# A change to a kernel

A Trainium2 kernel in raw Bass. Each change is traced through the code before it is run; then its result is given, and at the end why.

## The inputs

From the reference program:

~~~python
kernel_name = 'mk_seq_postln_d1_jaxref_r8_45ca34'
_drawn_inputs = setup_inputs
def setup_inputs(seed: int=0):
    np.random.seed(seed)
    _w = jnp.asarray
    def _L0_attn_setup():
        import jax, jax.numpy as jnp
        import numpy as np
        D_MODEL = 128
        NUM_HEADS = 16
        D_HEAD = D_MODEL // NUM_HEADS
        LAMBDA_INIT = 0.8
        EPS = 1e-05
        B, N = (4, 128)
        key = jax.random.key(seed)
        ks = jax.random.split(key, 10)
        w_scale = 1.0 / np.sqrt(D_MODEL)
        d2 = 2 * D_HEAD * NUM_HEADS
        return {'X': jax.random.normal(ks[0], (B, N, D_MODEL), jnp.float32), 'Wq': jax.random.normal(ks[1], (d2, D_MODEL), jnp.float32) * w_scale, 'Wk': jax.random.normal(ks[2], (d2, D_MODEL), jnp.float32) * w_scale, 'Wv': jax.random.normal(ks[3], (d2, D_MODEL), jnp.float32) * w_scale, 'Wo': jax.random.normal(ks[4], (D_MODEL, d2), jnp.float32) * w_scale, 'lq1': jax.random.normal(ks[5], (NUM_HEADS, D_HEAD), jnp.float32), 'lk1': jax.random.normal(ks[6], (NUM_HEADS, D_HEAD), jnp.float32), 'lq2': jax.random.normal(ks[7], (NUM_HEADS, D_HEAD), jnp.float32), 'lk2': jax.random.normal(ks[8], (NUM_HEADS, D_HEAD), jnp.float32), 'rms_scale': jnp.ones((2 * D_HEAD,), jnp.float32)}
    _L0_attn_in = _L0_attn_setup()
    def _L0_ffn_setup():
        import jax, jax.numpy as jnp
        import numpy as np
        key = jax.random.key(seed)
        k0, k1, k2, k3 = jax.random.split(key, 4)
        B, S, D, F, E = (8, 256, 128, 256, 8)
        x = jax.random.normal(k0, (B, S, D), dtype=jnp.float32)
        Wg = jax.random.normal(k1, (D, E), dtype=jnp.float32) * 0.02
        W1 = jax.random.normal(k2, (E, D, F), dtype=jnp.float32) * 0.02
        W2 = jax.random.normal(k3, (E, F, D), dtype=jnp.float32) * 0.02
        return {'x': x, 'Wg': Wg, 'W1': W1, 'W2': W2}
    _L0_ffn_in = _L0_ffn_setup()
    _d = {'L0_attn_X': _L0_attn_in['X'], 'L0_attn_Wq': _L0_attn_in['Wq'], 'L0_attn_Wk': _L0_attn_in['Wk'], 'L0_attn_Wv': _L0_attn_in['Wv'], 'L0_attn_Wo': _L0_attn_in['Wo'], 'L0_attn_lq1': _L0_attn_in['lq1'], 'L0_attn_lk1': _L0_attn_in['lk1'], 'L0_attn_lq2': _L0_attn_in['lq2'], 'L0_attn_lk2': _L0_attn_in['lk2'], 'L0_attn_rms_scale': _L0_attn_in['rms_scale'], 'L0_ffn_Wg': _L0_ffn_in['Wg'], 'L0_ffn_W1': _L0_ffn_in['W1'], 'L0_ffn_W2': _L0_ffn_in['W2']}
    _x0 = _d['L0_attn_X']
    _d['L0_attn_X'] = jax.random.normal(jax.random.fold_in(jax.random.key(seed), 1), (2, 1024, 128), dtype=_x0.dtype)
    del _x0
    return _d
def setup_inputs(seed=0):
    import zlib
    import numpy as np
    out = dict(_drawn_inputs(seed))
    spreads = {'L0_attn_rms_scale': (1.0, 0.2)}
    factors = {'L0_ffn_Wg': 8.0, 'L0_ffn_W1': 8.0, 'L0_ffn_W2': 8.0}
    for name, (base, spread) in spreads.items():
        noise = np.random.default_rng([zlib.crc32(name.encode()), seed]).standard_normal(out[name].shape)
        drawn = base * np.exp(spread * noise) if base else spread * noise
        out[name] = jnp.asarray(drawn.astype(out[name].dtype))
    for name, factor in factors.items():
        out[name] = (out[name] * factor).astype(out[name].dtype)
    return out
~~~

## The kernel

This version passes the check below. Parts that the changes do not touch are left out, as marked.

~~~python
from contextlib import ExitStack
import concourse.bass as bass
from concourse import mybir
ALU = mybir.AluOpType
ACT = mybir.ActivationFunctionType
AX = mybir.AxisListType
F32 = mybir.dt.float32
BF16 = mybir.dt.bfloat16
I32 = mybir.dt.int32
B, N, D = 2, 1024, 128
H, DH = 16, 8
E, F = 8, 256
T = B * N
CAP = T // E
LAMBDA_INIT, EPS = 0.8, 1e-5
SCALE = float(DH) ** -0.5
P = 128
BANK = 512
NT = N // P
TT = T // P
MAPS = 4
GB = 2 * H // MAPS
G = B * GB
ROWS = 9 * DH
SROWS = ROWS + 2
NBUF = 3
NRING = 3
NSLOT = 3
UNROLL = NBUF
MAX_FIRST, MAX_EARLY = [7, 6, 4, 5], [0, 3, 1, 2]
DIAGONALS = MAX_FIRST + MAX_EARLY
NDIAG = 4
INVERT_AFTER = 2
SHIFT_LAG = 3
COPY_STEP = 0
LATENCY, MASK_TIME, DIAG_TIME = 450, 5500, 5500
MAX_COST, EXP_COST, PRODUCT_COST = (2.5, 250), (2, 120), 4.7
PACE = 1.2
FAR = 1 << 30
LAG = 2
O_STEP = 1
def spans(lo, hi):
    out = []
    while lo < hi:
        end = min(hi, (lo // BANK + 1) * BANK)
        out.append((lo, end))
        lo = end
    return out
LOAD_INC = 7 * 16
N_SMALL = P // (2 * DH) + 9
N_QK = B * 2 * 2 * 2
N_EARLY_QK = 4
N_PROJ = N_QK + TT
PROJ_BANKS = 5
PROJ_FIRST = 9
N_BITS = 30
SEARCH = N_BITS // 2
QUADS = TT // 4
HALF_Q = QUADS // B
N_HID = E * 2 * QUADS
Y_SOON = 1
Y_BANKS = [3, 4, 0, 5, 6, 7]
def max_units(tiles):
    out = []
    for i in tiles:
        for n, (a, z) in enumerate(spans(0, P * i)):
            maps = max(1, 1 << (BANK // (z - a)).bit_length() - 1)
            out += [(i, n, c, c + min(maps, MAPS), a, z) for c in range(0, MAPS, min(maps, MAPS))]
    return out
def diagonal_unit(i):
    return (i, 2, 0, MAPS, P * i, P * (i + 1))
def has_diagonal(d, n):
    return n + (1 if d < len(MAX_FIRST) else 2) < G
def a_items(n):
    items = [("max", x) for x in max_units(MAX_FIRST)] if n + 1 < G else []
    done = len(items)
    if n + 2 < G:
        items += [("early", x) for x in max_units(MAX_EARLY)]
    if n + 1 < G:
        items.insert(min(done + SHIFT_LAG, len(items)), ("shift", None))
    return items
def b_items(step, n):
    items = [("diagonal", step)] if has_diagonal(step, n) else []
    items += [("score", (step, c, a, z)) for c in range(MAPS) for a, z in spans(P * step, N)]
    if step == O_STEP:
        items += [("out", 0), ("out", 1)]
    return items
def b_before(n, step=0):
    return sum(len(b_items(s, m)) for m in range(n) for s in range(NT)) + sum(len(b_items(s, n)) for s in range(step))
def a_before(n):
    return FIRST_A + sum(len(a_items(m)) for m in range(n))
FIRST_BATCH = [(0.3, "heads", 0), (0.35, "heads", 1), (0.4, "project", 0), (0.45, "project", 1),
# ... lines 93 to 105 left out
def pe_order(n):
    scores = [x for s in range(NT) for x in b_items(s, n)]
    maxima = a_items(n)
    first = -LAG if n else 0
    products = [(t, span) for t in range(first, NT - LAG) for span in spans(P * (t % NT), N)]
    a_done, b_done, masked = [0] * NRING, [0] * NRING, dict.fromkeys(range(-LAG, 0), MASK_TIME)
    def columns(kind, what):
        if kind in ("shift", "out", "diagonal"):
            return BANK
        return (what[-1] - what[-2]) * (what[3] - what[2] if kind in ("max", "early") else 1)
    def pe_cost(kind, what):
        return columns(kind, what) * (2 if kind in ("shift", "out") else 1)
    def reader_cost(kind, what, rate, fixed):
        return rate * columns(kind, what) + fixed
    work = sum(pe_cost(*x) for x in scores + maxima) + sum(PRODUCT_COST * (z - a) for _, (a, z) in products)
    pace = PACE * work / max(1, sum(reader_cost(*x, *MAX_COST) for x in maxima + [x for x in scores if x[0] == "diagonal"]))
    order, vector, now, due = [], [], 0, 0
    drained = None if n else 0
    copied = n == 0
    while scores or maxima or products:
        t_a = max(now, a_done[-NRING] + LATENCY) if maxima else FAR
        t_b = max(now, b_done[-NRING] + LATENCY) if scores else FAR
        if not copied and drained is not None and COPY_STEP in masked:
# ... lines 129 to 153 left out
        elif pick == "b":
            x = scores.pop(0)
            now += pe_cost(*x)
            b_done.append(max(now + LATENCY, b_done[-1]) + reader_cost(*x, *EXP_COST))
            order.append(("b", *x))
            if x[0] == "diagonal":
                due += reader_cost(*x, *MAX_COST) * pace
                vector.append((b_done[-1] + DIAG_TIME, *x))
            elif x[0] == "score" and (not scores or scores[0][0] != "score" or scores[0][1][0] > x[1][0]):
                masked[x[1][0]] = b_done[-1] + MASK_TIME
        else:
            t, (a, z) = products.pop(0)
            now += PRODUCT_COST * (z - a)
            order.append(("products", t, (a, z)))
            drained = now if t == -1 else drained
    vector = [x[1:] for x in sorted(vector, key=lambda x: x[0])]
    at = max((k for k, x in enumerate(vector) if x[0] == "max"), default=0)
    late = [x for x in vector[at + 1:] if x[0] == "diagonal" and x[1] < len(MAX_FIRST)]
    soon = [x for x in vector[:at] if x[0] == "diagonal" and x[1] >= len(MAX_FIRST)]
    vector = [x for x in vector[:at] if x not in soon] + late + vector[at:at + 1] + soon + [x for x in vector[at + 1:] if x not in late]
    return order, vector
N_B = b_before(1)
N_A = len(a_items(0))
FIRST_UNITS = [diagonal_unit(i) for i in MAX_FIRST + MAX_EARLY] + max_units(MAX_FIRST + MAX_EARLY)
EARLY_UNITS = [diagonal_unit(i) for i in MAX_EARLY] + max_units(MAX_EARLY)
FIRST_A = len(FIRST_UNITS) + 1 + len(EARLY_UNITS)
assert UNROLL * N_A % NRING == 0 and UNROLL * N_B % NRING == 0 and UNROLL * NT % NDIAG == 0 and UNROLL * NT % NSLOT == 0
def build(nc, X, XT, WqT, WkT, WvT, WoT, lq1, lk1, lq2, lk2, rms, Wg, W1, W2, c_ident, c_causal, c_same, c_before,
          c_weight, c_step, out):
    parts_dram = nc.dram_tensor("parts", (2, 3, G * MAPS * DH, N), BF16).ap()
    ctx = ExitStack()
    with ctx:
        def sb(name, shape, dt=F32):
            return ctx.enter_context(nc.sbuf_tensor(name, shape, dt))
        def sem(name):
            return ctx.enter_context(nc.semaphore(name))
# ... lines 190 to 195 left out
        w2 = sb("w2", [P, E, 2, D])
        ident = sb("ident", [P, P])
        identb = sb("identb", [P, P], BF16)
        causalf = sb("causalf", [P, P])
        causalb = sb("causalb", [P, P], BF16)
        same = sb("same", [P, P])
        before = sb("before", [P, P])
        lvec = sb("lvec", [P, 4, H, DH])
# ... lines 204 to 216 left out
        part_sb = [a_b[:, pa + u * 3 * BANK:pa + (u + 1) * 3 * BANK].rearrange("p (r n) -> p r n", r=3) for u in range(N_QK)]
        hT = [arena[:, e * 2 * T:(e + 1) * 2 * T].rearrange("p (f n) -> p f n", f=2) for e in range(E)]
        late_at, v_at = 6 * 2 * T, 7 * 2 * T
        rest = sb("rest", [P, NDIAG, BANK])
        v_all = arena[:, v_at:v_at + G * 2 * NT * 2 * DH].rearrange("p (g h t d) -> p g h t d", g=G, h=2, t=NT)
        oT = arena[:, late_at:late_at + N]
        o_all = sb("o_all", [P, G + 1, NT, 2, 2 * DH])
# ... lines 224 to 229 left out
        o_norm = arena[:, norm_at:norm_at + NT * MAPS * 2 * DH].rearrange("p (t c d) -> p t c d", t=NT, c=MAPS)
        rinv = sb("rinv", [P, NT, MAPS])
        o_two = sb("o_two", [P, NT, 2, 2 * DH])
        m_raw = sb("m_raw", [P, MAPS, NT, 3])
        m_neg = sb("m_neg", [P, MAPS * NT])
        m_parts = sb("m_parts", [P, 4, MAPS * NT], BF16)
        mT = sb("mT", [2 * MAPS * NT, P], BF16)
# ... lines 237 to 241 left out
        step = sb("step", [P, GB * NT * 2])
# ... lines 243 to 247 left out
        key = sb("key", [P, TT, E])
# ... lines 249 to 269 left out
        bank = [ctx.enter_context(nc.psum_tensor(f"bank{i}", [P, BANK], F32)) for i in range(8)]
        ring_a, ring_b, pv = bank[0:3], bank[3:6], bank[6:8]
        s_x = sem("s_x")
        s_x2 = sem("s_x2")
        s_masks = sem("s_masks")
        s_lam = sem("s_lam")
        s_w = sem("s_w")
        s_const = sem("s_const")
# ... lines 278 to 290 left out
        s_vgrp = sem("s_vgrp")
        s_load = [sem(f"s_load{u}") for u in range(NBUF)]
        s_afill = sem("s_afill")
        s_dmask = sem("s_dmask")
        s_dused = sem("s_dused")
        s_afree = sem("s_afree")
        s_bfill = sem("s_bfill")
        s_bfree = sem("s_bfree")
# ... lines 299 to 338 left out
        def heads_bank(q):
            return 3 if q == 3 else 0
        def project_bank(q):
            return 0 if q == 3 else 2
        def x1_bank(q):
            return q % HALF_Q + q // HALF_Q
        def logits_bank(q):
            return 2 + q // HALF_Q
        @block.sync
        def _(sp):
# ... lines 349 to 353 left out
            def store(u):
                b, half, qk, t0 = u // 8, u // 4 % 2, u // 2 % 2, u % 2 * BANK
                f0 = (2 * b + half) * P
                sp.dma_start(parts_dram[qk, :, f0:f0 + P, t0:t0 + BANK].rearrange("r p n -> p r n"),
                             part_sb[u][:, :, :]).then_inc(s_stored, 16)
# ... lines 359 to 368 left out
            def shift(n_done, buf):
                sp.wait_ge(s_afree, n_done)
                for r in range(2):
                    sp.dma_start(q_op[buf][ROWS + r:ROWS + r + 1, :, :].rearrange("a c (t q) -> a (c t) q", t=NT),
                                 mT[r * MAPS * NT:(r + 1) * MAPS * NT, :]).then_inc(s_shift, 16)
# ... lines 374 to 394 left out
            for dst, src in small:
                sp.dma_start(dst, src).then_inc(s_w, 16)
            def body(it, u, n):
                if n + 2 < G:
                    sp.wait_ge(s_bfree, it * (UNROLL * N_B) + (b_before(n) - (n - u) * N_B + NRING))
                    load(it * UNROLL + (u + 2), (u + 2) % NBUF)
                if n + 1 < G:
                    shift(it * (UNROLL * N_A) + (a_before(n) - (n - u) * N_A + a_items(n).index(("shift", None)) + 1), (u + 1) % NBUF)
            body(0, 0, 0)
            for n in range(1, G):
                body((n - 1) // UNROLL, (n - 1) % UNROLL + 1, n)
            for q in range(QUADS):
                sp.wait_ge(s_final, q + 1)
                b, n0 = q // HALF_Q, q % HALF_Q * BANK
                sp.dma_start(out[b, n0:n0 + BANK, :].rearrange("(t p) d -> p t d", p=P),
                             y[:, 4 * q:4 * q + 4, :]).then_inc(s_out, 16)
            sp.wait_ge(s_out, 16 * QUADS)
        @block.gpsimd
        def _(pool):
# ... lines 414 to 421 left out
            def block_low(k):
                pool.wait_ge(s_bmid, k + 1)
                nc.gpsimd.tensor_tensor(out=part_sb[N_EARLY_QK + k][:, 2, :], in0=block_sb[:, k % 6, :],
                                        in1=part_sb[N_EARLY_QK + k][:, 1, :], op=ALU.subtract).then_inc(s_blo, 1)
# ... lines 426 to 436 left out
            def waited(s, value):
                pool.wait_ge(s, value)
                pool.sem_inc(s_seen, 1)
            def over_sums(it, u):
                waited(s_rinv, it * UNROLL + (u + 1))
                nc.gpsimd.tensor_tensor(out=o_norm[:, :, :, :].rearrange("p t c d -> p (t c) d"),
                                        in0=o_tr[:, :, :, 0:2 * DH].rearrange("p t c d -> p (t c) d"),
                                        in1=rinv[:, :, :].rearrange("p t c -> p (t c)").unsqueeze(2).broadcast_to([P, NT * MAPS, 2 * DH]),
                                        op=ALU.mult).then_inc(s_ochain, 1)
# ... lines 446 to 453 left out
            def add_maps(it, u):
                waited(s_ochain, it * (UNROLL * 3) + (3 * u + 2))
                nc.gpsimd.tensor_tensor(out=o_all[:, bass.ds(it * UNROLL + u, 1), :, :, :].rearrange("p a t h d -> p (a t) h d"),
                                        in0=o_norm[:, :, 0:MAPS:2, :], in1=o_two[:, :, :, :], op=ALU.add).then_inc(s_ochain, 1)
            def body(it, u, n):
                nb, first = it * (UNROLL * N_B), b_before(n) - (n - u) * N_B
                for s in range(NT):
                    slot = (u * NT + s) % NSLOT
                    if has_diagonal(s, n):
                        waited(s_bfree, nb + (NRING + first + b_before(n, s) - b_before(n) + 1))
                        diagonal = rest[:, (u * NT + s) % NDIAG, :].rearrange("p (c k) -> p c k", c=MAPS)
                        nc.gpsimd.affine_select(out=diagonal, in_=diagonal, compare_op=ALU.is_ge, fill=-1.0e30, base=0,
                                                pattern=[[0, MAPS], [-1, P]], channel_multiplier=1).then_inc(s_dmask, 1)
                    waited(s_bfree, nb + (NRING + first + b_before(n, s + 1) - b_before(n)))
                    nc.gpsimd.affine_select(out=probs[slot][:, :, 0:P], in_=probs[slot][:, :, 0:P], compare_op=ALU.is_ge,
                                            fill=0.0, base=0, pattern=[[0, MAPS], [1, P]],
                                            channel_multiplier=-1).then_inc(s_mask, 1)
                    if s == O_STEP + 1:
                        over_sums(it, u)
                    if s == O_STEP + 2:
                        weigh_second(it, u)
                    if s == O_STEP + 3:
                        add_maps(it, u)
                    if s == O_STEP + 4 and n + 1 < G:
                        nxt = it * UNROLL + (u + 1)
                        nc.gpsimd.tensor_copy(v_grp[:, (u + 1) % NBUF, :, :, 0:2 * DH].rearrange("p h t d -> p (h t) d"),
                                              v_all[:, bass.ds(nxt, 1), :, :, :].rearrange("p a h t d -> p (a h t) d")).then_inc(s_vgrp, 1)
            body(0, 0, 0)
            for n in range(1, G):
                body((n - 1) // UNROLL, (n - 1) % UNROLL + 1, n)
            for stage in (over_sums, weigh_second, add_maps):
                stage(G // UNROLL, G % UNROLL)
        @block.scalar
        def _(act):
            nc.scalar.dma_start(wk[:, :], WkT).then_inc(s_x, 16)
            nc.scalar.dma_start(ident[:, :], c_ident).then_inc(s_masks, 16)
            nc.scalar.dma_start(causalf[:, :], c_causal).then_inc(s_masks, 16)
            for m, v in enumerate((lq1, lk1, lq2, lk2)):
                nc.scalar.dma_start(lvec[:, m, :, :].rearrange("p h d -> p (h d)"),
                                    v.rearrange("(a h) d -> a (h d)", a=1).partition_broadcast(P)).then_inc(s_lam, 16)
            def mid(u):
                act.wait_ge(s_rest, u + 1)
                nc.scalar.activation(part_sb[u][:, 1, :], rest[:, u % 2, :], ACT.Copy).then_inc(s_mid, 1)
            for u in range(N_EARLY_QK):
                act.wait_ge(s_proj, u + 1)
# ... lines 499 to 502 left out
            def block_mid(k):
                act.wait_ge(s_brest, k + 1)
                nc.scalar.activation(part_sb[N_EARLY_QK + k][:, 1, :], block_sb[:, k % 6, :], ACT.Copy).then_inc(s_bmid, 1)
# ... lines 506 to 527 left out
            def copy_out(it, u):
                act.wait_ge(s_pfree, it * (UNROLL * NT) + (NSLOT + (u + 1) * NT))
                for half in range(2):
                    nc.scalar.activation(oT[:, half * BANK:(half + 1) * BANK], pv[half][:, :], ACT.Copy).then_inc(s_ocopy, 1)
            def out_transposed(it, u, half, idx):
                act.wait_ge(s_bfill, it * (UNROLL * N_B) + (idx + 1))
                nc.scalar.activation(o_tr[:, 4 * half:4 * half + 4, :, :].rearrange("p t c d -> p (t c d)"), ring_b[idx % NRING][:, :],
                                     ACT.Copy).then_inc(s_bfree, 1)
            def body(it, u, n):
                nb, n8, first = it * (UNROLL * N_B), it * (UNROLL * NT), b_before(n) - (n - u) * N_B
                for s in range(NT):
                    slot = (u * NT + s) % NSLOT
                    act.wait_ge(s_pfree, n8 + (u * NT + s + 1))
                    for k, (kind, what) in enumerate(b_items(s, n)):
                        idx = first + b_before(n, s) - b_before(n) + k
                        if kind == "diagonal":
                            act.wait_ge(s_bfill, nb + (idx + 1))
                            if n or s >= NDIAG:
                                act.wait_ge(s_dused, n8 + (u * NT + s - NDIAG + 1))
                            nc.scalar.activation(rest[:, (u * NT + s) % NDIAG, :], ring_b[idx % NRING][:, :], ACT.Copy).then_inc(s_bfree, 1)
                            continue
                        if kind == "out":
                            if what == 0:
                                act.wait_ge(s_ouse, it * UNROLL + (u + 1))
                            out_transposed(it, u, what, idx)
                            continue
                        _, c, a, z = what
                        act.wait_ge(s_bfill, nb + (idx + 1))
                        nc.scalar.activation(probs[slot][:, c, a - P * s:z - P * s], ring_b[idx % NRING][:, 0:z - a],
                                             ACT.Exp, scale=SCALE).then_inc(s_bfree, 1)
                    if s == COPY_STEP and u >= 1:
                        copy_out(it, u - 1)
            body(0, 0, 0)
            for n in range(1, G):
                body((n - 1) // UNROLL, (n - 1) % UNROLL + 1, n)
            copy_out((G - 1) // UNROLL, (G - 1) % UNROLL)
            act.wait_ge(s_ouse, G + 1)
            for half in range(2):
                out_transposed(0, 0, half, b_before(G) + half)
            def exponentials(b):
                act.wait_ge(s_lgsub, b + 1)
                nc.scalar.activation(key[:, b * NT:(b + 1) * NT, :], pr[:, b * NT:(b + 1) * NT, :], ACT.Exp).then_inc(s_lgexp, 1)
# ... lines 570 to 594 left out
        def _(dve):
            nc.vector.memset(arena[64:P, 0:NBUF * nq // 2], 0.0).then_inc(s_const, 1)
            nc.vector.memset(oT[:, :], 1.0)
            nc.vector.memset(nlam[:, 0:1, :], 1.0)
            nc.vector.memset(m_parts[:, :, :], 0.0)
            nc.vector.memset(m_raw[:, :, :, :], -3.0e38).then_inc(s_const, 1)
            def low(u):
                dve.wait_ge(s_mid, u + 1)
                nc.vector.tensor_tensor(out=part_sb[u][:, 2, :], in0=rest[:, u % 2, :], in1=part_sb[u][:, 1, :],
                                        op=ALU.subtract).then_inc(s_lo, 1)
# ... lines 605 to 611 left out
                    low(u - 1)
            low(N_EARLY_QK - 1)
            dve.wait_ge(s_masks, 16 * 2)
            nc.vector.tensor_copy(identb[:, :], ident[:, :])
            nc.vector.tensor_copy(causalb[:, :], causalf[:, :]).then_inc(s_const, 1)
            dve.wait_ge(s_lam, 16 * 4)
            nc.vector.tensor_tensor(out=lprod[:, :, :, :], in0=lvec[:, 0:4:2, :, :], in1=lvec[:, 1:4:2, :, :], op=ALU.mult).then_inc(s_const, 1)
            dve.wait_ge(s_const, 4)
            nc.vector.tensor_reduce(out=lsum[:, :, :], in_=lprod[:, :, :, :], axis=AX.X, op=ALU.add).then_inc(s_const, 1)
            dve.wait_ge(s_lexp, 1)
            for b in range(B):
                nc.vector.scalar_tensor_tensor(out=nlam[:, 1 + b * GB:1 + (b + 1) * GB, :].rearrange("p g h -> p (g h)"),
                                               in0=lexp[:, 1, :], scalar=-LAMBDA_INIT, in1=lexp[:, 0, :],
                                               op0=ALU.add, op1=ALU.subtract).then_inc(s_const, 1)
            dve.wait_ge(s_const, 7)
            def take_max(unit, src):
                i, n, c0, c1, a, z = unit
                w = z - a
                return nc.vector.tensor_reduce(out=m_raw[:, c0:c1, i, n], in_=src[:, 0:(c1 - c0) * w].rearrange("p (c k) -> p c k", k=w),
                                               axis=AX.X, op=ALU.max)
            def split_max(a_done, chain, d_done=None):
                dve.wait_ge(s_afree, a_done)
                if d_done is not None:
                    dve.wait_ge(s_dused, d_done)
                nc.vector.tensor_reduce(out=m_neg[:, :], in_=m_raw[:, :, :, :].rearrange("p c t n -> p (c t) n"),
                                        axis=AX.X, op=ALU.max, negate=True).then_inc(s_mchain, 1)
                dve.wait_ge(s_mchain, chain + 1)
                nc.vector.tensor_copy(m_parts[:, 0, :], m_neg[:, :]).then_inc(s_mchain, 1)
                dve.wait_ge(s_mchain, chain + 2)
                nc.vector.tensor_tensor(out=m_parts[:, 1, :], in0=m_neg[:, :], in1=m_parts[:, 0, :],
                                        op=ALU.subtract).then_inc(s_mchain, 1)
            def copy_shift(idx, shifts):
                dve.wait_ge(s_shift, shifts)
                nc.vector.tensor_copy(mT[:, :], ring_a[idx % NRING][:, :].bitcast(BF16)[0:2 * MAPS * NT, 0:P]).then_inc(s_afree, 1)
            def invert_sums(it, u, b_done):
                dve.wait_ge(s_bfree, b_done)
                nc.vector.reciprocal(rinv[:, :, :], o_tr[:, :, :, 2 * DH]).then_inc(s_rinv, 1)
            idx = 0
            for unit in FIRST_UNITS:
                dve.wait_ge(s_afill, idx + 1)
                take_max(unit, ring_a[idx % NRING]).then_inc(s_afree, 1)
                idx += 1
            split_max(idx, 0)
            for k, unit in enumerate(EARLY_UNITS):
                if k == SHIFT_LAG:
                    dve.wait_ge(s_afill, idx + 1)
                    nc.vector.tensor_copy(mT[:, :], ring_a[idx % NRING][:, :].bitcast(BF16)[0:2 * MAPS * NT, 0:P]).then_inc(s_afree, 1)
                    idx += 1
                dve.wait_ge(s_afill, idx + 1)
                take_max(unit, ring_a[idx % NRING]).then_inc(s_afree, 1)
                idx += 1
            def body(it, u, n):
                na, n8 = it * (UNROLL * N_A), it * (UNROLL * NT)
                a = a_before(n) - (n - u) * N_A
                items = pe_order(n)[1]
                last_max = max((k for k, (kind, _) in enumerate(items) if kind == "max"), default=-1)
                outs = it * (UNROLL * N_B) + (b_before(n, O_STEP + 1) - (n - u) * N_B + NRING)
                for k, (kind, what) in enumerate(items):
                    if kind == "diagonal":
                        dve.wait_ge(s_dmask, n8 + (u * NT + what + 1))
                        take_max(diagonal_unit(DIAGONALS[what]), rest[:, (u * NT + what) % NDIAG, :]).then_inc(s_dused, 1)
                        if what == INVERT_AFTER:
                            invert_sums(it, u, outs)
                        continue
                    dve.wait_ge(s_afill, na + (a + 1))
                    if kind == "shift":
                        copy_shift(a, it * (UNROLL * 32) + 32 * (u + 1))
                    else:
                        take_max(what, ring_a[a % NRING]).then_inc(s_afree, 1)
                    a += 1
                    if k == last_max:
                        split_max(na + a, it * (UNROLL * 3) + 3 * (u + 1), n8 + (u * NT + len(MAX_FIRST)))
                if ("diagonal", INVERT_AFTER) not in items:
                    invert_sums(it, u, outs)
            body(0, 0, 0)
            for n in range(1, G - 1):
                body((n - 1) // UNROLL, (n - 1) % UNROLL + 1, n)
            chain = [0]
            def link(ins):
                chain[0] += 1
                ins.then_inc(s_dchain, 1)
                dve.wait_ge(s_dchain, chain[0])
            V = nc.vector
            def invert_root(x, n):
# ... lines 696 to 729 left out
            def quad_normalised(x, q):
                for t in range(4 * q, 4 * q + 4):
                    last = V.tensor_scalar(x[:, t, :], x[:, t, :], mv[:, t, 0:1], rstd[:, t:t + 1], ALU.subtract, ALU.mult)
                return last
# ... lines 734 to 739 left out
            def first_layernorm(b):
                invert_root(rstd[:, b * NT:(b + 1) * NT], NT)
                for q in range(b * HALF_Q, (b + 1) * HALF_Q):
                    quad_normalised(x_tok, q).then_inc(s_x1, 1)
# ... lines 744 to 781 left out
            def wide(x):
                return x.unsqueeze(2).broadcast_to([P, TT, E])
# ... lines 784 to 848 left out
        def _(pe):
            def projection(i):
                dst, last = bank[3 + i % PROJ_BANKS], i - PROJ_BANKS
                if 0 <= last < N_EARLY_QK:
                    pe.wait_ge(s_rest, last + 1)
                elif N_EARLY_QK <= last < N_QK:
                    pe.wait_ge(s_block, last - N_EARLY_QK + 1)
                elif last >= N_QK:
                    pe.wait_ge(s_vcopy, last - N_QK + 1)
                if i < N_QK:
                    b, half, w, t0 = i // 8, i // 4 % 2, (wq, wk)[i // 2 % 2], i % 2 * BANK
                    nc.tensor.matmul(dst[:, :], w[:, half * P:(half + 1) * P],
                                     xT[:, b * N + t0:b * N + t0 + BANK], start=True, stop=True).then_inc(s_proj, 1)
                else:
                    t = i - N_QK
                    nc.tensor.matmul(dst[:, 0:2 * DH * H], xT[:, t * P:(t + 1) * P], wv[:, :],
                                     start=True, stop=True).then_inc(s_vproj, 1)
            pe.wait_ge(s_x, 16 * 4)
            for i in range(PROJ_FIRST - 1):
                projection(i)
            pe.wait_ge(s_x2, 16 * 2)
            projection(PROJ_FIRST - 1)
            def max_unit(buf, unit, dst, masked=False):
                i, n, c0, c1, a, z = unit
                for c in range(c0, c1):
                    at = (c - c0) * (z - a)
                    last = nc.tensor.matmul(dst[:, at:at + z - a], q_op[buf][:, c, i * P:(i + 1) * P], k_op[buf][:, c, a:z],
                                            start=True, stop=not masked)
                    if masked:
                        last = nc.tensor.matmul(dst[:, at:at + P], identb[:, :], causalb[:, :], start=False, stop=True)
                return last
            def shift_unit(idx, chain, free):
                pe.wait_ge(s_mchain, chain)
                pe.wait_ge(s_afree, free)
                nc.tensor.transpose(ring_a[idx % NRING][:, :].bitcast(BF16)[:, 0:P],
                                    m_parts[:, :, :].rearrange("p r n -> p (r n)"), identb[:, :]).then_inc(s_afill, 1)
            def out_unit(half, idx, free):
                pe.wait_ge(s_bfree, free)
                for t in range(4):
                    last = nc.tensor.transpose(ring_b[idx % NRING][:, t * P:(t + 1) * P],
                                               oT[:, half * BANK + t * P:half * BANK + (t + 1) * P], ident[:, :])
                last.then_inc(s_bfill, 1)
# ... lines 891 to 895 left out
            for idx, (buf, unit) in enumerate(first):
                if buf is None:
                    shift_unit(idx, 3, idx - 2)
                else:
                    if idx == len(FIRST_UNITS):
                        pe.wait_ge(s_load[1], LOAD_INC)
                    if idx >= NRING:
                        pe.wait_ge(s_afree, idx - 2)
                    max_unit(buf, unit, ring_a[idx % NRING], masked=unit[1] == 2).then_inc(s_afill, 1)
                if idx % 2 and i < N_PROJ:
                    projection(i)
                    i += 1
# ... lines 908 to 944 left out
            def x1_transposed(q):
                pe.wait_ge(s_x1, q + 1)
                for t in range(4):
                    last = nc.tensor.transpose(bank[x1_bank(q)][:, t * P:(t + 1) * P], x_tok[:, 4 * q + t, :], ident[:, :])
                last.then_inc(s_x1t, 1)
# ... lines 950 to 956 left out
            def body(it, u, n):
                na, nb = it * (UNROLL * N_A), it * (UNROLL * N_B)
                a, b_idx = a_before(n) - (n - u) * N_A, b_before(n) - (n - u) * N_B
                between = list(FIRST_BATCH) if n == G - 1 else []
                pe.wait_ge(s_shift, it * (UNROLL * 32) + 32 * (u + 1))
                loaded = False
                order, _ = pe_order(n)
                for k, (where, kind, what) in enumerate(order):
                    while between and k >= between[0][0] * len(order):
                        _, name, q = between.pop(0)
                        to_logits[name](q)
                    if (kind == "early" or kind == "diagonal" and what >= len(MAX_FIRST)) and not loaded:
                        pe.wait_ge(s_load[(u + 2) % NBUF], it * LOAD_INC + ((u + 2) // NBUF + 1) * LOAD_INC)
                        loaded = True
                    if kind == "score":
                        s, c, lo, hi = what
                        pe.wait_ge(s_bfree, nb + (b_idx + 1))
                        nc.tensor.matmul(ring_b[b_idx % NRING][:, 0:hi - lo], k_op[u % NBUF][:, c, s * P:(s + 1) * P],
                                         q_op[u % NBUF][:, c, lo:hi], start=True, stop=True).then_inc(s_bfill, 1)
                        b_idx += 1
                    elif kind == "diagonal":
                        pe.wait_ge(s_bfree, nb + (b_idx + 1))
                        max_unit((u + (1 if what < len(MAX_FIRST) else 2)) % NBUF, diagonal_unit(DIAGONALS[what]),
                                 ring_b[b_idx % NRING]).then_inc(s_bfill, 1)
                        b_idx += 1
                    elif kind == "out":
                        out_unit(what, b_idx, nb + (b_idx + 1))
                        b_idx += 1
                    elif where == "products":
                        products(it, u * NT + kind, what)
                    elif kind == "shift":
                        shift_unit(a, it * (UNROLL * 3) + 3 * (u + 2), na + (a - 2))
                        a += 1
                    else:
                        pe.wait_ge(s_afree, na + (a - 2))
                        max_unit((u + (2 if kind == "early" else 1)) % NBUF, what, ring_a[a % NRING]).then_inc(s_afill, 1)
                        a += 1
            pe.sem_inc(s_pfree, NSLOT)
            body(0, 0, 0)
            for n in range(1, G):
                body((n - 1) // UNROLL, (n - 1) % UNROLL + 1, n)
            for t in range(G * NT - LAG, G * NT):
                for span in spans(P * (t % NT), N):
# ... lines 1000 to 1047 left out
_INS = ["X", "XT", "WqT", "WkT", "WvT", "WoT", "lq1", "lk1", "lq2", "lk2", "rms", "Wg", "W1", "W2",
        "c_ident", "c_causal", "c_same", "c_before", "c_weight", "c_step"]
def kernel(**inputs):
# ... lines 1051 to 1076 left out
    args = [nc.dram_tensor(n, a.shape, mybir.dt.from_np(a.dtype), kind="ExternalInput").ap() for n, a in ins.items()]
    args.append(nc.dram_tensor("out", (B, N, D), F32, kind="ExternalOutput").ap())
# ... lines 1079 to 1081 left out
~~~

## The check

Each version is built for the chip and then run in the instruction-level simulator with its race detector on. The run must end, and the outputs must be finite and agree with the reference within bounds. A version can fail by a data race, a semaphore race, a deadlock, NaN or inf, wrong values, a read of memory that it has not written, or a refusal by the build. The simulator fills memory that was never written with NaN and refuses most reads of bytes that still belong to an earlier tile.

## Change 1, to the kernel above

~~~diff
--- before.py
+++ after.py
@@ -28,12 +28,10 @@
 NSLOT = 3
 UNROLL = NBUF
 MAX_FIRST, MAX_EARLY = [7, 6, 4, 5], [0, 3, 1, 2]
-DIAGONALS = MAX_FIRST + MAX_EARLY
-NDIAG = 4
-INVERT_AFTER = 2
+INVERT_AFTER = 10
 SHIFT_LAG = 3
 COPY_STEP = 0
-LATENCY, MASK_TIME, DIAG_TIME = 450, 5500, 5500
+LATENCY, MASK_TIME = 450, 5500
 MAX_COST, EXP_COST, PRODUCT_COST = (2.5, 250), (2, 120), 4.7
 PACE = 1.2
 FAR = 1 << 30
@@ -63,14 +61,12 @@
 def max_units(tiles):
     out = []
     for i in tiles:
-        for n, (a, z) in enumerate(spans(0, P * i)):
+        for n, (a, z) in enumerate(spans(0, P * (i + 1))):
             maps = max(1, 1 << (BANK // (z - a)).bit_length() - 1)
             out += [(i, n, c, c + min(maps, MAPS), a, z) for c in range(0, MAPS, min(maps, MAPS))]
     return out
-def diagonal_unit(i):
-    return (i, 2, 0, MAPS, P * i, P * (i + 1))
-def has_diagonal(d, n):
-    return n + (1 if d < len(MAX_FIRST) else 2) < G
+def holds_diagonal(unit):
+    return unit[-1] > P * unit[0]
 def a_items(n):
     items = [("max", x) for x in max_units(MAX_FIRST)] if n + 1 < G else []
     done = len(items)
@@ -80,8 +76,7 @@
         items.insert(min(done + SHIFT_LAG, len(items)), ("shift", None))
     return items
 def b_items(step, n):
-    items = [("diagonal", step)] if has_diagonal(step, n) else []
-    items += [("score", (step, c, a, z)) for c in range(MAPS) for a, z in spans(P * step, N)]
+    items = [("score", (step, c, a, z)) for c in range(MAPS) for a, z in spans(P * step, N)]
     if step == O_STEP:
         items += [("out", 0), ("out", 1)]
     return items
@@ -110,7 +105,7 @@
     products = [(t, span) for t in range(first, NT - LAG) for span in spans(P * (t % NT), N)]
     a_done, b_done, masked = [0] * NRING, [0] * NRING, dict.fromkeys(range(-LAG, 0), MASK_TIME)
     def columns(kind, what):
-        if kind in ("shift", "out", "diagonal"):
+        if kind in ("shift", "out"):
             return BANK
         return (what[-1] - what[-2]) * (what[3] - what[2] if kind in ("max", "early") else 1)
     def pe_cost(kind, what):
@@ -118,7 +113,7 @@
     def reader_cost(kind, what, rate, fixed):
         return rate * columns(kind, what) + fixed
     work = sum(pe_cost(*x) for x in scores + maxima) + sum(PRODUCT_COST * (z - a) for _, (a, z) in products)
-    pace = PACE * work / max(1, sum(reader_cost(*x, *MAX_COST) for x in maxima + [x for x in scores if x[0] == "diagonal"]))
+    pace = PACE * work / max(1, sum(reader_cost(*x, *MAX_COST) for x in maxima))
     order, vector, now, due = [], [], 0, 0
     drained = None if n else 0
     copied = n == 0
@@ -156,28 +151,21 @@
             now += pe_cost(*x)
             b_done.append(max(now + LATENCY, b_done[-1]) + reader_cost(*x, *EXP_COST))
             order.append(("b", *x))
-            if x[0] == "diagonal":
-                due += reader_cost(*x, *MAX_COST) * pace
-                vector.append((b_done[-1] + DIAG_TIME, *x))
-            elif x[0] == "score" and (not scores or scores[0][0] != "score" or scores[0][1][0] > x[1][0]):
+            if x[0] == "score" and (not scores or scores[0][0] != "score" or scores[0][1][0] > x[1][0]):
                 masked[x[1][0]] = b_done[-1] + MASK_TIME
         else:
             t, (a, z) = products.pop(0)
             now += PRODUCT_COST * (z - a)
             order.append(("products", t, (a, z)))
             drained = now if t == -1 else drained
-    vector = [x[1:] for x in sorted(vector, key=lambda x: x[0])]
-    at = max((k for k, x in enumerate(vector) if x[0] == "max"), default=0)
-    late = [x for x in vector[at + 1:] if x[0] == "diagonal" and x[1] < len(MAX_FIRST)]
-    soon = [x for x in vector[:at] if x[0] == "diagonal" and x[1] >= len(MAX_FIRST)]
-    vector = [x for x in vector[:at] if x not in soon] + late + vector[at:at + 1] + soon + [x for x in vector[at + 1:] if x not in late]
+    vector = [x[1:] for x in vector]
     return order, vector
 N_B = b_before(1)
 N_A = len(a_items(0))
-FIRST_UNITS = [diagonal_unit(i) for i in MAX_FIRST + MAX_EARLY] + max_units(MAX_FIRST + MAX_EARLY)
-EARLY_UNITS = [diagonal_unit(i) for i in MAX_EARLY] + max_units(MAX_EARLY)
+FIRST_UNITS = max_units(MAX_FIRST + MAX_EARLY)
+EARLY_UNITS = max_units(MAX_EARLY)
 FIRST_A = len(FIRST_UNITS) + 1 + len(EARLY_UNITS)
-assert UNROLL * N_A % NRING == 0 and UNROLL * N_B % NRING == 0 and UNROLL * NT % NDIAG == 0 and UNROLL * NT % NSLOT == 0
+assert UNROLL * N_A % NRING == 0 and UNROLL * N_B % NRING == 0 and UNROLL * NT % NSLOT == 0
 def build(nc, X, XT, WqT, WkT, WvT, WoT, lq1, lk1, lq2, lk2, rms, Wg, W1, W2, c_ident, c_causal, c_same, c_before,
           c_weight, c_step, out):
     parts_dram = nc.dram_tensor("parts", (2, 3, G * MAPS * DH, N), BF16).ap()
@@ -196,8 +184,7 @@
         w2 = sb("w2", [P, E, 2, D])
         ident = sb("ident", [P, P])
         identb = sb("identb", [P, P], BF16)
-        causalf = sb("causalf", [P, P])
-        causalb = sb("causalb", [P, P], BF16)
+        causal = sb("causal", [P, BANK])
         same = sb("same", [P, P])
         before = sb("before", [P, P])
         lvec = sb("lvec", [P, 4, H, DH])
@@ -217,7 +204,8 @@
         part_sb = [a_b[:, pa + u * 3 * BANK:pa + (u + 1) * 3 * BANK].rearrange("p (r n) -> p r n", r=3) for u in range(N_QK)]
         hT = [arena[:, e * 2 * T:(e + 1) * 2 * T].rearrange("p (f n) -> p f n", f=2) for e in range(E)]
         late_at, v_at = 6 * 2 * T, 7 * 2 * T
-        rest = sb("rest", [P, NDIAG, BANK])
+        rest = sb("rest", [P, 2, BANK])
+        summed = rest[:, :, :].rearrange("p r n -> p (r n)").bitcast(BF16).rearrange("p (r n) -> p r n", n=BANK)
         v_all = arena[:, v_at:v_at + G * 2 * NT * 2 * DH].rearrange("p (g h t d) -> p g h t d", g=G, h=2, t=NT)
         oT = arena[:, late_at:late_at + N]
         o_all = sb("o_all", [P, G + 1, NT, 2, 2 * DH])
@@ -230,7 +218,7 @@
         o_norm = arena[:, norm_at:norm_at + NT * MAPS * 2 * DH].rearrange("p (t c d) -> p t c d", t=NT, c=MAPS)
         rinv = sb("rinv", [P, NT, MAPS])
         o_two = sb("o_two", [P, NT, 2, 2 * DH])
-        m_raw = sb("m_raw", [P, MAPS, NT, 3])
+        m_raw = sb("m_raw", [P, MAPS, NT, 2])
         m_neg = sb("m_neg", [P, MAPS * NT])
         m_parts = sb("m_parts", [P, 4, MAPS * NT], BF16)
         mT = sb("mT", [2 * MAPS * NT, P], BF16)
@@ -291,8 +279,6 @@
         s_vgrp = sem("s_vgrp")
         s_load = [sem(f"s_load{u}") for u in range(NBUF)]
         s_afill = sem("s_afill")
-        s_dmask = sem("s_dmask")
-        s_dused = sem("s_dused")
         s_afree = sem("s_afree")
         s_bfill = sem("s_bfill")
         s_bfree = sem("s_bfree")
@@ -459,11 +445,6 @@
                 nb, first = it * (UNROLL * N_B), b_before(n) - (n - u) * N_B
                 for s in range(NT):
                     slot = (u * NT + s) % NSLOT
-                    if has_diagonal(s, n):
-                        waited(s_bfree, nb + (NRING + first + b_before(n, s) - b_before(n) + 1))
-                        diagonal = rest[:, (u * NT + s) % NDIAG, :].rearrange("p (c k) -> p c k", c=MAPS)
-                        nc.gpsimd.affine_select(out=diagonal, in_=diagonal, compare_op=ALU.is_ge, fill=-1.0e30, base=0,
-                                                pattern=[[0, MAPS], [-1, P]], channel_multiplier=1).then_inc(s_dmask, 1)
                     waited(s_bfree, nb + (NRING + first + b_before(n, s + 1) - b_before(n)))
                     nc.gpsimd.affine_select(out=probs[slot][:, :, 0:P], in_=probs[slot][:, :, 0:P], compare_op=ALU.is_ge,
                                             fill=0.0, base=0, pattern=[[0, MAPS], [1, P]],
@@ -487,7 +468,7 @@
         def _(act):
             nc.scalar.dma_start(wk[:, :], WkT).then_inc(s_x, 16)
             nc.scalar.dma_start(ident[:, :], c_ident).then_inc(s_masks, 16)
-            nc.scalar.dma_start(causalf[:, :], c_causal).then_inc(s_masks, 16)
+            nc.scalar.dma_start(causal[:, BANK - P:BANK], c_causal).then_inc(s_masks, 16)
             for m, v in enumerate((lq1, lk1, lq2, lk2)):
                 nc.scalar.dma_start(lvec[:, m, :, :].rearrange("p h d -> p (h d)"),
                                     v.rearrange("(a h) d -> a (h d)", a=1).partition_broadcast(P)).then_inc(s_lam, 16)
@@ -540,12 +521,6 @@
                     act.wait_ge(s_pfree, n8 + (u * NT + s + 1))
                     for k, (kind, what) in enumerate(b_items(s, n)):
                         idx = first + b_before(n, s) - b_before(n) + k
-                        if kind == "diagonal":
-                            act.wait_ge(s_bfill, nb + (idx + 1))
-                            if n or s >= NDIAG:
-                                act.wait_ge(s_dused, n8 + (u * NT + s - NDIAG + 1))
-                            nc.scalar.activation(rest[:, (u * NT + s) % NDIAG, :], ring_b[idx % NRING][:, :], ACT.Copy).then_inc(s_bfree, 1)
-                            continue
                         if kind == "out":
                             if what == 0:
                                 act.wait_ge(s_ouse, it * UNROLL + (u + 1))
@@ -596,6 +571,7 @@
             nc.vector.memset(arena[64:P, 0:NBUF * nq // 2], 0.0).then_inc(s_const, 1)
             nc.vector.memset(oT[:, :], 1.0)
             nc.vector.memset(nlam[:, 0:1, :], 1.0)
+            nc.vector.memset(causal[:, 0:BANK - P], 0.0)
             nc.vector.memset(m_parts[:, :, :], 0.0)
             nc.vector.memset(m_raw[:, :, :, :], -3.0e38).then_inc(s_const, 1)
             def low(u):
@@ -612,8 +588,7 @@
                     low(u - 1)
             low(N_EARLY_QK - 1)
             dve.wait_ge(s_masks, 16 * 2)
-            nc.vector.tensor_copy(identb[:, :], ident[:, :])
-            nc.vector.tensor_copy(causalb[:, :], causalf[:, :]).then_inc(s_const, 1)
+            nc.vector.tensor_copy(identb[:, :], ident[:, :]).then_inc(s_const, 1)
             dve.wait_ge(s_lam, 16 * 4)
             nc.vector.tensor_tensor(out=lprod[:, :, :, :], in0=lvec[:, 0:4:2, :, :], in1=lvec[:, 1:4:2, :, :], op=ALU.mult).then_inc(s_const, 1)
             dve.wait_ge(s_const, 4)
@@ -624,15 +599,20 @@
                                                in0=lexp[:, 1, :], scalar=-LAMBDA_INIT, in1=lexp[:, 0, :],
                                                op0=ALU.add, op1=ALU.subtract).then_inc(s_const, 1)
             dve.wait_ge(s_const, 7)
-            def take_max(unit, src):
+            def take_max(unit, slot):
                 i, n, c0, c1, a, z = unit
-                w = z - a
+                w, src = z - a, ring_a[slot]
+                if holds_diagonal(unit):
+                    for c in range(c0, c1):
+                        here = slice((c - c0) * w, (c - c0 + 1) * w)
+                        last = nc.vector.tensor_tensor_reduce(out=summed[:, slot, here], in0=src[:, here],
+                                                              in1=causal[:, BANK - w:BANK], scale=1.0, scalar=-3.0e38,
+                                                              op0=ALU.add, op1=ALU.max, accum_out=m_raw[:, c, i, n:n + 1])
+                    return last
                 return nc.vector.tensor_reduce(out=m_raw[:, c0:c1, i, n], in_=src[:, 0:(c1 - c0) * w].rearrange("p (c k) -> p c k", k=w),
                                                axis=AX.X, op=ALU.max)
-            def split_max(a_done, chain, d_done=None):
+            def split_max(a_done, chain):
                 dve.wait_ge(s_afree, a_done)
-                if d_done is not None:
-                    dve.wait_ge(s_dused, d_done)
                 nc.vector.tensor_reduce(out=m_neg[:, :], in_=m_raw[:, :, :, :].rearrange("p c t n -> p (c t) n"),
                                         axis=AX.X, op=ALU.max, negate=True).then_inc(s_mchain, 1)
                 dve.wait_ge(s_mchain, chain + 1)
@@ -649,7 +629,7 @@
             idx = 0
             for unit in FIRST_UNITS:
                 dve.wait_ge(s_afill, idx + 1)
-                take_max(unit, ring_a[idx % NRING]).then_inc(s_afree, 1)
+                take_max(unit, idx % NRING).then_inc(s_afree, 1)
                 idx += 1
             split_max(idx, 0)
             for k, unit in enumerate(EARLY_UNITS):
@@ -658,30 +638,26 @@
                     nc.vector.tensor_copy(mT[:, :], ring_a[idx % NRING][:, :].bitcast(BF16)[0:2 * MAPS * NT, 0:P]).then_inc(s_afree, 1)
                     idx += 1
                 dve.wait_ge(s_afill, idx + 1)
-                take_max(unit, ring_a[idx % NRING]).then_inc(s_afree, 1)
+                take_max(unit, idx % NRING).then_inc(s_afree, 1)
                 idx += 1
             def body(it, u, n):
-                na, n8 = it * (UNROLL * N_A), it * (UNROLL * NT)
+                na = it * (UNROLL * N_A)
                 a = a_before(n) - (n - u) * N_A
                 items = pe_order(n)[1]
                 last_max = max((k for k, (kind, _) in enumerate(items) if kind == "max"), default=-1)
                 outs = it * (UNROLL * N_B) + (b_before(n, O_STEP + 1) - (n - u) * N_B + NRING)
                 for k, (kind, what) in enumerate(items):
-                    if kind == "diagonal":
-                        dve.wait_ge(s_dmask, n8 + (u * NT + what + 1))
-                        take_max(diagonal_unit(DIAGONALS[what]), rest[:, (u * NT + what) % NDIAG, :]).then_inc(s_dused, 1)
-                        if what == INVERT_AFTER:
-                            invert_sums(it, u, outs)
-                        continue
                     dve.wait_ge(s_afill, na + (a + 1))
                     if kind == "shift":
                         copy_shift(a, it * (UNROLL * 32) + 32 * (u + 1))
                     else:
-                        take_max(what, ring_a[a % NRING]).then_inc(s_afree, 1)
+                        take_max(what, a % NRING).then_inc(s_afree, 1)
                     a += 1
                     if k == last_max:
-                        split_max(na + a, it * (UNROLL * 3) + 3 * (u + 1), n8 + (u * NT + len(MAX_FIRST)))
-                if ("diagonal", INVERT_AFTER) not in items:
+                        split_max(na + a, it * (UNROLL * 3) + 3 * (u + 1))
+                    if k == INVERT_AFTER:
+                        invert_sums(it, u, outs)
+                if len(items) <= INVERT_AFTER:
                     invert_sums(it, u, outs)
             body(0, 0, 0)
             for n in range(1, G - 1):
@@ -868,14 +844,12 @@
                 projection(i)
             pe.wait_ge(s_x2, 16 * 2)
             projection(PROJ_FIRST - 1)
-            def max_unit(buf, unit, dst, masked=False):
+            def max_unit(buf, unit, dst):
                 i, n, c0, c1, a, z = unit
                 for c in range(c0, c1):
                     at = (c - c0) * (z - a)
                     last = nc.tensor.matmul(dst[:, at:at + z - a], q_op[buf][:, c, i * P:(i + 1) * P], k_op[buf][:, c, a:z],
-                                            start=True, stop=not masked)
-                    if masked:
-                        last = nc.tensor.matmul(dst[:, at:at + P], identb[:, :], causalb[:, :], start=False, stop=True)
+                                            start=True, stop=True)
                 return last
             def shift_unit(idx, chain, free):
                 pe.wait_ge(s_mchain, chain)
@@ -901,7 +875,7 @@
                         pe.wait_ge(s_load[1], LOAD_INC)
                     if idx >= NRING:
                         pe.wait_ge(s_afree, idx - 2)
-                    max_unit(buf, unit, ring_a[idx % NRING], masked=unit[1] == 2).then_inc(s_afill, 1)
+                    max_unit(buf, unit, ring_a[idx % NRING]).then_inc(s_afill, 1)
                 if idx % 2 and i < N_PROJ:
                     projection(i)
                     i += 1
@@ -965,7 +939,7 @@
                     while between and k >= between[0][0] * len(order):
                         _, name, q = between.pop(0)
                         to_logits[name](q)
-                    if (kind == "early" or kind == "diagonal" and what >= len(MAX_FIRST)) and not loaded:
+                    if kind == "early" and not loaded:
                         pe.wait_ge(s_load[(u + 2) % NBUF], it * LOAD_INC + ((u + 2) // NBUF + 1) * LOAD_INC)
                         loaded = True
                     if kind == "score":
@@ -973,11 +947,6 @@
                         pe.wait_ge(s_bfree, nb + (b_idx + 1))
                         nc.tensor.matmul(ring_b[b_idx % NRING][:, 0:hi - lo], k_op[u % NBUF][:, c, s * P:(s + 1) * P],
                                          q_op[u % NBUF][:, c, lo:hi], start=True, stop=True).then_inc(s_bfill, 1)
-                        b_idx += 1
-                    elif kind == "diagonal":
-                        pe.wait_ge(s_bfree, nb + (b_idx + 1))
-                        max_unit((u + (1 if what < len(MAX_FIRST) else 2)) % NBUF, diagonal_unit(DIAGONALS[what]),
-                                 ring_b[b_idx % NRING]).then_inc(s_bfill, 1)
                         b_idx += 1
                     elif kind == "out":
                         out_unit(what, b_idx, nb + (b_idx + 1))
~~~

### Trace

1. The diff, hunk by hunk.
- Constants: `DIAGONALS`, `NDIAG` and `DIAG_TIME` go; `INVERT_AFTER` goes from 2 to 10, and now counts DVE items.
- `max_units` covers `spans(0, P * (i + 1))`; `holds_diagonal` is new; `b_items` loses its diagonal item.
- `pe_order`: diagonal costs and the reordering of `vector` are removed.
- `FIRST_UNITS`, `EARLY_UNITS`, the assert.
- SBUF: `causalf`/`causalb` become `causal` [P,512] fp32; `rest` shrinks to 2 rows with the bf16 view `summed`; `m_raw` has 2 columns.
- Semaphores `s_dmask` and `s_dused` are gone.
- Pool and ACT lose their diagonal branches.
- DVE: a memset of `causal`, `take_max` with `tensor_tensor_reduce`, `split_max` without `d_done`, `invert_sums` at `k == INVERT_AFTER`.
- PE: the masked matmul and the diagonal branch go; the load wait is keyed on "early".

2. Counts. With w=128 a unit holds 4 maps, w=256 holds 2, w=384 or 512 holds 1. Units per tile i=0..7: 1, 2, 4, 4, 5, 6, 8, 8. `MAX_FIRST` gives 8+8+5+6=27, `MAX_EARLY` 1+4+2+4=11. So `N_A`=27+11+1=39 and `FIRST_A`=38+1+11=50. The old first phase was 8 diagonals plus 30 units, then 1, then 4+7: also 50. Projections 9 to 31 need 23 odd indices and 50 items give 25. `N_B` is (8·4 + 4·4) + 2 = 50. The assert sees 117, 150 and 24, all divisible by 3.

3. Indices in the bodies. For n=1, it=0 and u=1: a = 50+39-0 = 89 = `a_before(1)`. For n=4, it=1, u=1: na=117, a=`a_before(4)`-117, which sums to `a_before(4)`; the slot is unaffected since 117 is a multiple of 3. For n=14, `a_items` has 27 maxima and a shift at index 27; for n=15 it is empty. `b_before(n)` is 50n. DVE, PE and SP all derive from the same functions.

4. Is `m_raw` fully written? Tile 3 has one span (0,512); tile 4 has (0,512),(512,640); tile 7 ends with (512,1024). So n is 0 or 1, inside the last dimension of 2. Tiles 0 to 3 never write n=1, which keeps -3.0e38 from the memset and cannot win the max.

5. The mask. For `holds_diagonal`, z exceeds P·i, so z = P(i+1), and the last 128 of w columns are the diagonal block. `causal[:, BANK - w:BANK]` ends in the c_causal block and starts with zeros. Orientation: the old matmul with the identity as lhsT gave `causalb` as it stands, rows being queries. The new add uses the same row and column order. For tile 6, w=384, columns 128:512 read 256 zero columns and then the block. Other spans, such as (0,512) of tile 7, go to the plain reduce and are wholly below the diagonal.

6. Who writes `causal` before the first read? The memset covers 0:384 and precedes the `m_raw` memset on DVE, whose increment counts towards `s_const`; the DMA part is covered by `dve.wait_ge(s_masks, 16 * 2)`. The count to 7: arena memset 1, m_raw 2, identb 3, lprod 4, lsum 5, two nlam 7. Moving the third increment to the identb copy leaves `dve.wait_ge(s_const, 4)` and 7 reachable.

7. Operand legality. in0 is PSUM fp32, in1 SBUF fp32: one PSUM tensor input, which the PSUM page of the Trainium skill permits for VectorE. The output is bf16 in SBUF, so the PSUM write rule is not involved. `accum_out` is an fp32 [P,1] slice. Could the builder object to a bf16 `out` as low-precision accumulation? The accumulated value lands in fp32 `m_raw`; the printed lines do not show what the builder's check looks at, so a small risk stays. Numerically the maximum only shifts the exponent, so a rounded one would cancel in the normalisation.

8. `summed` bytes. `rest` is 2·512 fp32 = 2048 bf16 = 4 rows of 512; slots 0..2 fit. Early use: `mid(u)` on ACT reads `rest[:, u % 2, :]`, and `low(N_EARLY_QK - 1)` waits `s_mid` 4 before any `take_max`. The DVE reads in `low` precede it on the same strictly ordered queue. Rewrites of one slot: unit idx waits `s_afill` idx+1, and PE gave that only after `s_afree` idx-2, hence after unit idx-3 finished. Maps within a unit write disjoint `here` ranges.

9. Waits that left with the blocks. `s_dused` kept ACT from overwriting `rest` and made `split_max` wait for diagonals. ACT no longer writes there, and the diagonals are counted in `s_afree`, which `split_max` awaits. `s_dmask` ordered Pool's select, which is gone. Pool's `waited` also increments `s_seen`, now fewer times; no printed line waits on `s_seen`.

10. The q_op shift rows. Could the shift DMA for head n+1 land while a maximum of n+1 is still read? All 27 maxima precede the shift item, and `shift` waits `s_afree` through that item. Early units of n+1 ran in body n-1. The load wait: at n=1 (u=1) early units use buffer 0 and wait `s_load[0]` for 2·112; maxima use buffer 2, awaited in body 0. No diagonal item now reads ahead of that wait. `load` of n+2 waits for all b items of head n-1, the buffer's last user.

11. `split_max` placement. `vector` is kept in append order; the "a" append is in omitted lines of pe_order, where the leading time must still be present for `x[1:]`. The diff leaves those lines alone. Maxima pop in list order, so k=26 is the last one, followed by early, shift, early.

12. Can `invert_sums` at k=10 deadlock? DVE stops after item 10 until ACT frees the two outs of step 1, the 18th b item. PE can run to a item 13; item 14 needs item 11. So the 18 b items must come before a item 14 in PE order. By the model, work is about 20.5k+19.5k+21.7k=61.6k, reader cost about 57.1k, pace about 1.29. A 512-column item adds about 1980 to `due`, so item 14 falls near 27k. The b items cost about 2·8704+18·120=19.6k of reader time, so they come first. The pick rule is partly left out, so this is an estimate. For n=14 the pace is larger, about 1.6, with more margin.

13. The opposite cycle: Pool's `over_sums` after step 2 waits for `s_rinv`, delaying the step 3 mask and products t=3. PE must place a item 10 (near 20k) before products t=3 (step 3 done, about 33k, plus 5.5k). It does by a wide margin. `rinv` reuse: `outs` follows ACT's `s_ouse` wait, whose releasing line is left out; `invert_sums` keeps that wait. At n=14 there are 28 items, so k=10 is reached once; the final inversion is in unchanged lines.

14. Space: `causal` costs 2048 bytes against 768, `rest` saves 4096, and `m_raw` shrinks. There is net room.

15. No fault follows. The riskiest new access is `tensor_tensor_reduce` writing `summed` over `rest`; it is closed by `low`'s `s_mid` wait and the ring's `s_afree` idx-2 wait. What remains is the inversion's position in a partly unseen order and the builder's view of the bf16 output. The forecast is a pass.

Verdict before the run: it passes the check (chance of passing: 84 in 100).

### Result

The version passed the check. It also gave the right result on a Trainium2 chip.

## Why change 1 passed

A near version failed with a data race:

~~~text
RaceCondition: Single-core race (core 0)
WRITE(summed) without proper synchronization with prior op WRITE(summed) which is DVE instruction #24, but this WRITE is only synchronized with DVE instructions through #22.
Prior Instruction I-2245 : DVE TENSOR_TENSOR_REDUCE_ADD_MAX wait:S[s_afill]>=5 out=[dt.bfloat16@summed_set:[[512, 128], [1, 512]], dt.float32@m_raw_set+15:[[64, 128], [1, 1]]] in=[dt.float32@bank1_set:[[512, 128], [1, 512]], dt.float32@causal_set:[[512, 128], [1, 512]], -300000000000000000000000000000000000000, 1] isa_opcode=174 verify=True op_name=TENSOR_TENSOR_REDUCE_ADD_MAX rd1_en=True subdim=0 shape=CustomDveShape.TTSS imm2=0.0 row=1 perf_max=0 stateful=False 
[cut]
~~~

From that version to this one (the hunks that bear on the fault; 6 others are left out):

~~~diff
--- before.py
+++ after.py
@@ -187,5 +186,4 @@
         identb = sb("identb", [P, P], BF16)
         causal = sb("causal", [P, BANK])
-        summed = sb("summed", [P, BANK], BF16)
         same = sb("same", [P, P])
         before = sb("before", [P, P])
@@ -208,4 +206,5 @@
         late_at, v_at = 6 * 2 * T, 7 * 2 * T
         rest = sb("rest", [P, 2, BANK])
+        summed = rest[:, :, :].rearrange("p r n -> p (r n)").bitcast(BF16).rearrange("p (r n) -> p r n", n=BANK)
         v_all = arena[:, v_at:v_at + G * 2 * NT * 2 * DH].rearrange("p (g h t d) -> p g h t d", g=G, h=2, t=NT)
         oT = arena[:, late_at:late_at + N]
@@ -610,10 +600,11 @@
                                                op0=ALU.add, op1=ALU.subtract).then_inc(s_const, 1)
             dve.wait_ge(s_const, 7)
-            def take_max(unit, src):
+            def take_max(unit, slot):
                 i, n, c0, c1, a, z = unit
-                w = z - a
+                w, src = z - a, ring_a[slot]
                 if holds_diagonal(unit):
                     for c in range(c0, c1):
-                        last = nc.vector.tensor_tensor_reduce(out=summed[:, 0:w], in0=src[:, (c - c0) * w:(c - c0 + 1) * w],
+                        here = slice((c - c0) * w, (c - c0 + 1) * w)
+                        last = nc.vector.tensor_tensor_reduce(out=summed[:, slot, here], in0=src[:, here],
                                                               in1=causal[:, BANK - w:BANK], scale=1.0, scalar=-3.0e38,
                                                               op0=ALU.add, op1=ALU.max, accum_out=m_raw[:, c, i, n:n + 1])
@@ -639,5 +630,5 @@
             for unit in FIRST_UNITS:
                 dve.wait_ge(s_afill, idx + 1)
-                take_max(unit, ring_a[idx % NRING]).then_inc(s_afree, 1)
+                take_max(unit, idx % NRING).then_inc(s_afree, 1)
                 idx += 1
             split_max(idx, 0)
@@ -648,5 +639,5 @@
                     idx += 1
                 dve.wait_ge(s_afill, idx + 1)
-                take_max(unit, ring_a[idx % NRING]).then_inc(s_afree, 1)
+                take_max(unit, idx % NRING).then_inc(s_afree, 1)
                 idx += 1
             def body(it, u, n):
@@ -661,5 +652,5 @@
                         copy_shift(a, it * (UNROLL * 32) + 32 * (u + 1))
                     else:
-                        take_max(what, ring_a[a % NRING]).then_inc(s_afree, 1)
+                        take_max(what, a % NRING).then_inc(s_afree, 1)
                     a += 1
                     if k == last_max:
~~~

The likeliest place to break was the throwaway output of the new `tensor_tensor_reduce`. It is written by each unit that holds a diagonal and read by nobody. The line that keeps it right is `out=summed[:, slot, here]`: each ring slot has its own row and each map its own columns.

The near version wrote `out=summed[:, 0:w]` into one row. The message's prior instruction waits `s_afill` 5, so it is idx 4. It reads bank1 (4 % 3) and writes `m_raw` offset 15, which is map 0, tile 7, n 1 (7·2 + 1). The later write is likely idx 5, map 1 of tile 7. PE filled that unit after `pe.wait_ge(s_afree, idx - 2)`, that is 3 increments, so only units 0 to 2 were known finished. That fits #24 against "through" #22.

With a row per slot, the previous writer of a row is at the latest unit idx-3. The same wait covers exactly that unit, and the DVE's `s_afill` wait carries it over. Where one unit has several maps, `here` keeps their columns apart. The rule, that queue order alone does not order two DVE writes, comes from the message.

The trace in hindsight. The forecast was right, and by the right cause. Step 8 decided it: slots 0 to 2, the `idx - 2` wait, disjoint `here` ranges. Step 8 is thin in one place: for the `low` reads before the first `summed` write it leans on a "strictly ordered queue". The firmer closure is `dve.wait_ge(s_const, 4)` and `dve.wait_ge(s_const, 7)`, whose later increments come from DVE instructions behind `low`. Steps 11 and 12 rested on left-out lines of `pe_order`, and 12 and 13 on time estimates. The pass settles the doubts of step 7 (bf16 `out` at the builder) and of steps 12 and 13 (no deadlock over `invert_sums`). The chip run gave the right result as well.

To carry over. When a fused reduction gains a discarded output, treat that scratch as a real buffer: find how many units back the existing semaphore waits prove finished, and check that no two writes nearer than that share bytes, maps within one unit included.
